# A change to a kernel

A Trainium2 kernel in raw Bass. Each change is traced through the code before it is run; then its result is given, and at the end why.

## The inputs

From the reference program:

~~~python
kernel_name = 'mk_cond_resid_d2_seqx_r8_403dd4'
~~~

The reference program's inputs, by name, type and shape:

~~~text
x: float32 [8, 128, 512]
itok_B_0_23: int32 [8]
itok_B_2_6: int32 [8]
L0_cond_W: float32 [512, 512]
L0_cond_b: float32 [512]
L0_cond_lora_As: float32 [32, 512, 16]
L0_cond_lora_Bs: float32 [32, 16, 512]
L1_cond_W_gate: float32 [1376, 512]
L1_cond_W_up: float32 [1376, 512]
L1_cond_W_down: float32 [512, 1376]
L1_cond_A_gate: float32 [1, 16, 16, 512]
L1_cond_B_gate: float32 [1, 16, 1376, 16]
L1_cond_A_up: float32 [1, 16, 16, 512]
L1_cond_B_up: float32 [1, 16, 1376, 16]
L1_cond_A_down: float32 [1, 16, 16, 1376]
L1_cond_B_down: float32 [1, 16, 512, 16]
~~~

## The kernel

This version passes the check below.

~~~python
from contextlib import ExitStack
import concourse.bass as bass
from concourse import mybir
P = 128
F32 = mybir.dt.float32
F32R = mybir.dt.float32r
I32 = mybir.dt.int32
ALU = mybir.AluOpType
ACT = mybir.ActivationFunctionType
SEQS, SEQ_LEN, H, F, RANK = 8, 128, 512, 1376, 16
SLOTS0, SLOTS1 = 32, 16
TOKENS = SEQS * SEQ_LEN
HALF = TOKENS // 2
PAIRS = SEQS // 2
PAIR = 2 * SEQ_LEN
KT = H // P
FT = -(-F // P)
F_LAST = F - (FT - 1) * P
BLOCK = 4
BLOCKS = (FT - 1) // BLOCK
TAIL = FT - BLOCKS * BLOCK
BW = 2 * P
STAGE_A = KT // 2
STAGE_F = STAGE_A + 1
STAGE_BF = KT // 2
STAGE_BD = STAGE_BF + FT
C_MASK0, C_MASK1, C_SB, C_LB, C_ST, C_LT = 0, PAIR, 2 * PAIR, 2 * PAIR + 1, 2 * PAIR + 2, 2 * PAIR + 3
C_COLS = 2 * PAIR + 4
CREDIT = 2
WARM_UP = 14
def build(nc, xT, indices, w0T, bias, a0, b0, wgT, wuT, agu, bgu, wdT, ad, ad_last, bd, consts, outT):
    with ExitStack() as ctx:
        def sb(name, shape, dt=F32):
            return ctx.enter_context(nc.sbuf_tensor(name, shape, dt))
        def bank(name):
            return ctx.enter_context(nc.psum_tensor(name, [P, HALF], F32))
        def sem(name):
            return ctx.enter_context(nc.semaphore(name))
        b0_rows = nc.dram_tensor("b0_rows", (SEQS * RANK, H), F32, kind="Internal").ap()
        bgu_rows = nc.dram_tensor("bgu_rows", (SEQS * RANK, 2 * F), F32, kind="Internal").ap()
        bd_rows = nc.dram_tensor("bd_rows", (SEQS * RANK, H), F32, kind="Internal").ap()
        idx = sb("idx", [1, 2 * SEQS], I32)
        cst = sb("cst", [P, C_COLS])
        bias_sb = sb("bias_sb", [P, KT])
        x = sb("x", [P, KT, TOKENS])
        x1_hi = sb("x1_hi", [P, KT, TOKENS], F32R)
        x1_lo_sb = sb("x1_lo", [P, KT, TOKENS], F32R)
        act_hi = sb("act_hi", [P, BLOCK, TOKENS], F32R)
        act_lo = sb("act_lo", [P, BLOCK, TOKENS], F32R)
        raw_w = sb("raw_w", [P, 2, 2, KT, P])
        w_hi = sb("w_hi", [P, 2, 2, KT, P], F32R)
        w_lo = sb("w_lo", [P, 2, 2, KT, P], F32R)
        raw_agu = sb("raw_agu", [P, SEQS, 2, KT, RANK])
        raw_b = sb("raw_b", [P, 2, PAIRS, 2, P])
        b_x = sb("b_x", [P, 2, PAIRS, 2, P], F32R)
        raw_d = sb("raw_d", [P, 2, BLOCK, P])
        wd_hi = sb("wd_hi", [P, 2, BLOCK, P], F32R)
        wd_lo = sb("wd_lo", [P, 2, BLOCK, P], F32R)
        raw_a = sb("raw_a", [P, SEQS, BLOCK, RANK])
        a_x = sb("a_x", [P, BLOCK, 2, 2, 4 * RANK], F32R)
        t_low = sb("t_low", [P, PAIR])
        t_sum = sb("t_sum", [P, PAIR])
        t_gu = sb("t_gu", [P, PAIR])
        zeros = sb("zeros", [P, HALF], F32R)
        t_rep = sb("t_rep", [P, 2, 2, PAIR])
        t_x = sb("t_x", [P, PAIRS, PAIR], F32R)
        tgu_x = sb("tgu_x", [P, PAIRS, 2, PAIR], F32R)
        sil = sb("sil", [P, 2, HALF])
        act = sb("act", [P, 2, HALF])
        t_bank = [bank("t_bank0"), bank("t_bank1")]
        d_bank = [bank("d_bank0"), bank("d_bank1")]
        gu_bank = [[bank(f"gu_bank{h}{o}") for o in range(2)] for h in range(2)]
        wide = [gu_bank[0][0], gu_bank[0][1], gu_bank[1][0], gu_bank[1][1]]
        l0_bank = wide + [d_bank[0], d_bank[1], wide[0], wide[1]]
        tail_bank = [d_bank[0], d_bank[1]] + wide + [d_bank[0], d_bank[1]]
        idx_in, cst_in = sem("idx_in"), sem("cst_in")
        x_in = [sem(f"x_in{k}") for k in range(KT)]
        x_in_late = sem("x_in_late")
        w_in = [[sem(f"w_in{s}{o}") for o in range(2)] for s in range(2)]
        agu_in, a0_in, ad_in = sem("agu_in"), sem("a0_in"), sem("ad_in")
        b0_gathered, bgu_gathered, bd_gathered = sem("b0_gathered"), sem("bgu_gathered"), sem("bd_gathered")
        b_in = [sem("b_in0"), sem("b_in1")]
        d_in = [sem("d_in0"), sem("d_in1")]
        w_hi_ok, w_ok, w_free = sem("w_hi_ok"), sem("w_ok"), sem("w_free")
        w0_hi_ok, w0_ok = sem("w0_hi_ok"), sem("w0_ok")
        f_hi_ok, f_ok = sem("f_hi_ok"), sem("f_ok")
        b_hi_ok, b_ok = sem("b_hi_ok"), sem("b_ok")
        d_hi_ok, d_ok, d_free = sem("d_hi_ok"), sem("d_ok"), sem("d_free")
        a_hi_ok, a_ok, a_free = sem("a_hi_ok"), sem("a_ok"), sem("a_free")
        x_hi_ok, x_lo_dve, x_lo_pool = sem("x_hi_ok"), sem("x_lo_dve"), sem("x_lo_pool")
        t_psum_ok, t_step, t_rep_ok, t_hi_ok, t_ok = (
            sem("t_psum_ok"), sem("t_step"), sem("t_rep_ok"), sem("t_hi_ok"), sem("t_ok"))
        l0_ok, x1_ok, x1_hi_ok = sem("l0_ok"), sem("x1_ok"), sem("x1_hi_ok")
        x1_lo_dve, x1_lo_pool = sem("x1_lo_dve"), sem("x1_lo_pool")
        gate_ok, up_ok, silu_ok, act_ok = sem("gate_ok"), sem("up_ok"), sem("silu_ok"), sem("act_ok")
        act_hi_ok, act_lo_ok = sem("act_hi_ok"), sem("act_lo_ok")
        down_ok, added = sem("down_ok"), sem("added")
        zeros_ok, out_done = sem("zeros_ok"), sem("out_done")
        def cols(h):
            return slice(h * HALF, (h + 1) * HALF)
        def f32(ap):
            return ap.bitcast(F32)
        def w_in_count(s):
            return 16 * (s // 2 + 1 - (1 if s % 2 == STAGE_A % 2 else 0)) if s > STAGE_A else 16
        def f_in_count(b, j):
            return b * (16 * BLOCK // 2) + w_in_count(STAGE_F + j)
        def b_in_count(b, j):
            return b * (64 * BLOCK // 2) + 64 * ((STAGE_BF + j) // 2 + 1)
        def w_slot(j):
            return (STAGE_F + j) % 2
        def b_slot(j):
            return (STAGE_BF + j) % 2
        def agu_views(w, s):
            half, a, e = s // 4, s % 4 // 2, s % 2
            to = w[:, STAGE_A % 2, half, :, 64 * a:64 * a + 64].rearrange("p k (o e r) -> p k o e r", o=2, e=2)
            return to[:, :, :, e, :], raw_agu[:, s].rearrange("p o k r -> p k o r")
        def a_part(h, part):
            return a_x[:, :, h, part, :].rearrange("p k (s r) -> p k s r", s=SEQS // 2)
        def a_whole(h):
            return raw_a[:, h * SEQS // 2:(h + 1) * SEQS // 2].rearrange("p s k r -> p k s r")
        block = ctx.enter_context(nc.Block())
        @block.sync
        def _(sp):
            def load_x(k):
                sp.dma_start(x[:, k, cols(0)], xT[0, :, k]).then_inc(x_in[k], 16)
            def load_w0(s, outs=(0, 1)):
                for o in outs:
                    sp.dma_start(raw_w[:, s, o, :, :], w0T[2 * s + o]).then_inc(w_in[s][o], 16)
            def load_b(slot, rows, c0, width, done):
                for q in range(4):
                    src = rows[:, bass.ds(c0, width)].rearrange("(a p) f -> p a f", a=PAIRS)
                    dst = raw_b[32 * q:32 * q + 32, slot, :, :, :].rearrange("p a o f -> p a (o f)")
                    sp.dma_start(dst[:, :, 0:width], src).then_inc(done, 16)
            load_w0(0, (0,))
            load_x(1)
            load_x(3)
            sp.dma_start(idx[:, :], indices).then_inc(idx_in, 16)
            load_w0(0, (1,))
            load_w0(1)
            sp.dma_start(x[:, :, cols(1)], xT[1]).then_inc(x_in_late, 16)
            sp.wait_ge(idx_in, 16)
            slot0 = [sp.value_load(idx[0:1, s:s + 1], min_val=0, max_val=SLOTS0 - 1) for s in range(SEQS)]
            for s in range(SEQS):
                sp.dma_start(raw_a[:, s, :, :],
                             a0[bass.ds(slot0[s], 1)].rearrange("a p k r -> (a p) k r")).then_inc(a0_in, 16)
            for s in range(SEQS):
                sp.dma_start(b0_rows[s * RANK:(s + 1) * RANK, :],
                             b0[bass.ds(slot0[s], 1)].rearrange("a r f -> (a r) f")).then_inc(b0_gathered, 16)
            slot1 = [sp.value_load(idx[0:1, SEQS + s:SEQS + s + 1], min_val=0, max_val=SLOTS1 - 1)
                     for s in range(SEQS)]
            for s in range(2):
                sp.dma_start(raw_agu[:, s, :, :, :],
                             agu[bass.ds(slot1[s], 1)].rearrange("a p o k r -> (a p) o k r")).then_inc(agu_in, 16)
            sp.wait_ge(b0_gathered, 16 * SEQS)
            load_b(0, b0_rows, 0, BW, b_in[0])
            load_b(1, b0_rows, BW, BW, b_in[1])
            for s in range(2, SEQS):
                sp.dma_start(raw_agu[:, s, :, :, :],
                             agu[bass.ds(slot1[s], 1)].rearrange("a p o k r -> (a p) o k r")).then_inc(agu_in, 16)
            for s in range(SEQS):
                sp.dma_start(bgu_rows[s * RANK:(s + 1) * RANK, :],
                             bgu[bass.ds(slot1[s], 1)].rearrange("a r f -> (a r) f")).then_inc(bgu_gathered, 16)
            def load_f_w(b, j, width=P):
                t = b * BLOCK + j
                if j >= 2:
                    sp.wait_ge(f_ok, t - 1)
                else:
                    sp.wait_ge(w_ok, STAGE_A - j)
                for o, w in ((0, wgT), (1, wuT)):
                    src = w[:, bass.ds(t * P, width)].rearrange("(k p) f -> p k f", p=P)
                    sp.dma_start(raw_w[:, w_slot(j), o, :, 0:width], src).then_inc(w_in[w_slot(j)][o], 16)
            def load_f_b(b, j):
                t = b * BLOCK + j
                sp.wait_ge(b_ok, t + (STAGE_BF - 1))
                load_b(b_slot(j), bgu_rows, t * BW, BW, b_in[b_slot(j)])
            def load_last_f_b(t):
                slot = b_slot(t)
                sp.wait_ge(b_ok, t + (STAGE_BF - 1))
                for q in range(4):
                    for o in range(2):
                        src = bgu_rows[:, t * BW + o * F_LAST:t * BW + (o + 1) * F_LAST]
                        sp.dma_start(raw_b[32 * q:32 * q + 32, slot, :, o, 0:F_LAST],
                                     src.rearrange("(a p) f -> p a f", a=PAIRS)).then_inc(b_in[slot], 16)
            def load_down_a(b, tiles):
                tail = isinstance(b, int)
                whole = tiles - 1 if tail else tiles
                sp.wait_ge(a_ok, b + 1)
                for s in range(SEQS):
                    src = ad[bass.ds(slot1[s], 1), :, bass.ds(b * BLOCK, whole), :]
                    sp.dma_start(raw_a[:, s, 0:whole, :], src.rearrange("a p k r -> (a p) k r")).then_inc(ad_in, 16)
                    if tail:
                        src = ad_last[bass.ds(slot1[s], 1)].rearrange("a p r -> (a p) r")
                        sp.dma_start(raw_a[0:F_LAST, s, whole, :], src).then_inc(ad_in, 16)
            def load_down_w(b, ht, tiles):
                whole = tiles - 1 if isinstance(b, int) else tiles
                sp.wait_ge(d_ok, b * KT + (ht + 1))
                src = wdT[bass.ds(b * (BLOCK * P), whole * P), ht * P:(ht + 1) * P]
                sp.dma_start(raw_d[:, ht % 2, 0:whole, :],
                             src.rearrange("(k p) f -> p k f", p=P)).then_inc(d_in[ht % 2], 16)
                if whole < tiles:
                    sp.dma_start(raw_d[0:F_LAST, ht % 2, whole, :],
                                 wdT[F - F_LAST:F, ht * P:(ht + 1) * P]).then_inc(d_in[ht % 2], 16)
            load_f_w(0, 0)
            sp.wait_ge(bgu_gathered, 16 * SEQS)
            load_f_b(0, 0)
            load_f_w(0, 1)
            load_f_b(0, 1)
            for s in range(SEQS):
                sp.dma_start(bd_rows[s * RANK:(s + 1) * RANK, :],
                             bd[bass.ds(slot1[s], 1)].rearrange("a r f -> (a r) f")).then_inc(bd_gathered, 16)
            with sp.Fori(0, BLOCKS) as b:
                load_f_w(b, 2)
                load_f_b(b, 2)
                load_f_w(b, 3)
                load_f_b(b, 3)
                load_down_a(b, BLOCK)
                load_down_w(b, 0, BLOCK)
                load_down_w(b, 1, BLOCK)
                load_f_w(b, 4)
                load_f_b(b, 4)
                load_down_w(b, 2, BLOCK)
                load_down_w(b, 3, BLOCK)
                load_f_w(b, 5)
                load_f_b(b, 5)
            load_f_w(BLOCKS, 2, F_LAST)
            load_last_f_b(FT - 1)
            load_down_a(BLOCKS, TAIL)
            for ht in range(2):
                load_down_w(BLOCKS, ht, TAIL)
            sp.wait_ge(bd_gathered, 16 * SEQS)
            for o in range(KT // 2):
                sp.wait_ge(b_ok, STAGE_BD + o - 1)
                load_b((STAGE_BD + o) % 2, bd_rows, o * BW, BW, b_in[(STAGE_BD + o) % 2])
                load_down_w(BLOCKS, 2 + o, TAIL)
            for ht in range(KT):
                for h in range(2):
                    sp.wait_ge(added, CREDIT + BLOCKS * 2 * KT + 2 * ht + h + 1)
                    sp.dma_start(outT[ht, :, cols(h)], x[:, ht, cols(h)]).then_inc(out_done, 16)
            sp.wait_ge(out_done, 16 * 2 * KT)
        @block.scalar
        def _(eng):
            eng.sem_inc(silu_ok, CREDIT)
            for k in (0, 2):
                eng.dma_start(x[:, k, cols(0)], xT[0, :, k]).then_inc(x_in[k], 16)
            eng.dma_start(cst[:, :], consts).then_inc(cst_in, 16)
            eng.dma_start(bias_sb[:, :], bias).then_inc(cst_in, 16)
            eng.wait_ge(zeros_ok, 1)
            eng.activation(act[0:1, 0, 0:2], f32(zeros[0:1, 0:2]), ACT.Silu)
            def round_to(out, in_, scale=1.0):
                return eng.activation(out, in_, ACT.Copy, scale=scale)
            def x_hi(h, k):
                eng.wait_ge(x_in_late if h else x_in[k], 16)
                round_to(act_hi[:, k, cols(h)], x[:, k, cols(h)]).then_inc(x_hi_ok, 1)
            def b_hi_part(slot):
                round_to(b_x[:, slot], raw_b[:, slot], cst[:, C_SB:C_SB + 1]).then_inc(b_hi_ok, 1)
            def a_hi_part():
                for h in range(2):
                    last = round_to(a_part(h, 0), a_whole(h))
                last.then_inc(a_hi_ok, 1)
            def t_hi_part(n, out, in_):
                eng.wait_ge(t_rep_ok, n)
                round_to(out, in_, cst[:, C_ST:C_ST + 1]).then_inc(t_hi_ok, 1)
            def x1_hi_part(h, ot):
                eng.wait_ge(x1_ok, h * KT + ot + 1)
                round_to(x1_hi[:, ot, cols(h)], x[:, ot, cols(h)]).then_inc(x1_hi_ok, 1)
            eng.wait_ge(w_in[0][0], 16)
            round_to(w_hi[:, 0, 0], raw_w[:, 0, 0]).then_inc(w0_hi_ok, 1)
            for k in range(KT):
                x_hi(0, k)
            eng.wait_ge(w_in[0][1], 16)
            round_to(w_hi[:, 0, 1], raw_w[:, 0, 1]).then_inc(w_hi_ok, 1)
            eng.wait_ge(w_in[1][0], 16)
            eng.wait_ge(w_in[1][1], 16)
            round_to(w_hi[:, 1], raw_w[:, 1]).then_inc(w_hi_ok, 1)
            for k in range(KT):
                x_hi(1, k)
            eng.wait_ge(a0_in, 16 * SEQS)
            a_hi_part()
            eng.wait_ge(cst_in, 32)
            for s in range(2):
                eng.wait_ge(b_in[s], 64)
                b_hi_part(s)
            for h in range(2):
                t_hi_part(h + 1, t_x[:, 2 * h:2 * h + 2, :], t_rep[:, 0])
            for ot in range(KT):
                x1_hi_part(0, ot)
            eng.wait_ge(agu_in, 16 * SEQS)
            eng.wait_ge(w_free, 1)
            for s in range(SEQS):
                dst, src = agu_views(w_hi, s)
                last = round_to(dst, src)
            last.then_inc(w_hi_ok, 1)
            for ot in range(KT):
                x1_hi_part(1, ot)
            def f_hi(b, j, more=0):
                for o in range(2):
                    eng.wait_ge(w_in[w_slot(j)][o], f_in_count(b, j))
                if j == 1:
                    eng.wait_ge(t_psum_ok, 4)
                else:
                    eng.wait_ge(w_free, b * BLOCK + (STAGE_A + max(j - 1, 0)))
                round_to(w_hi[:, w_slot(j)], raw_w[:, w_slot(j)]).then_inc(f_hi_ok, 1)
                b_f_hi(b, j, more)
            def b_f_hi(b, j, more=0):
                eng.wait_ge(b_in[b_slot(j)], b_in_count(b, j) + more)
                if j >= 2:
                    eng.wait_ge(up_ok, b * (2 * BLOCK) + 2 * j)
                b_hi_part(b_slot(j))
            def a_d_hi(b, landed):
                eng.wait_ge(ad_in, landed)
                eng.wait_ge(a_free, b + 1)
                a_hi_part()
            def d_hi_part(b, ht, landed):
                eng.wait_ge(d_in[ht % 2], landed)
                if ht >= 2 and isinstance(b, int):
                    eng.wait_ge(d_free, ht - 1)
                elif ht >= 2:
                    eng.wait_ge(down_ok, b * (2 * KT) + (2 * ht - 2))
                round_to(wd_hi[:, ht % 2], raw_d[:, ht % 2]).then_inc(d_hi_ok, 1)
            def gate_tile(b, j, rows):
                for h in range(2):
                    n = 2 * (b * BLOCK + j) + h
                    eng.wait_ge(gate_ok, n + 1)
                    eng.wait_ge(act_ok, n + 1)
                    eng.activation(sil[0:rows, h], gu_bank[h][0][0:rows], ACT.Silu).then_inc(silu_ok, 1)
                for h in range(2):
                    n = 2 * (b * BLOCK + j) + h
                    eng.wait_ge(act_ok, CREDIT + n + 1)
                    round_to(act_hi[0:rows, j, cols(h)], act[0:rows, h]).then_inc(act_hi_ok, 1)
            f_hi(0, 0)
            for h in range(2):
                t_hi_part(3 + h, tgu_x[:, 2 * h:2 * h + 2, :, :],
                          t_rep[:, :, :, :].rearrange("p o a t -> p a o t"))
                if h == 0:
                    f_hi(0, 1)
            with eng.Fori(0, BLOCKS) as b:
                gate_tile(b, 0, P)
                f_hi(b, 2)
                gate_tile(b, 1, P)
                f_hi(b, 3)
                a_d_hi(b, 16 * SEQS * (b + 1))
                gate_tile(b, 2, P)
                f_hi(b, 4)
                for ht in range(2):
                    d_hi_part(b, ht, 32 * b + 16)
                gate_tile(b, 3, P)
                f_hi(b, 5)
                for ht in range(2, KT):
                    d_hi_part(b, ht, 32 * b + 32)
            extra = [64 if (STAGE_BD + o) % 2 == b_slot(TAIL - 1) else 0 for o in range(2)]
            gate_tile(BLOCKS, 0, P)
            f_hi(BLOCKS, 2, 64)
            a_d_hi(BLOCKS, 16 * SEQS * (BLOCKS + 2))
            d_hi_part(BLOCKS, 0, 32 * BLOCKS + 32)
            gate_tile(BLOCKS, 1, P)
            d_hi_part(BLOCKS, 1, 32 * BLOCKS + 32)
            b_f_hi(BLOCKS, TAIL, extra[0])
            gate_tile(BLOCKS, 2, F_LAST)
            b_f_hi(BLOCKS, TAIL + 1, extra[1])
            t_hi_part(5, t_x[:, 0:2, :], t_rep[:, 0])
            d_hi_part(BLOCKS, 2, 32 * BLOCKS + 64)
            t_hi_part(6, t_x[:, 2:4, :], t_rep[:, 0])
            d_hi_part(BLOCKS, 3, 32 * BLOCKS + 64)
        @block.vector
        def _(eng):
            eng.sem_inc(act_ok, CREDIT)
            eng.sem_inc(d_ok, CREDIT)
            eng.sem_inc(added, CREDIT)
            def minus(out, whole, hi):
                return eng.tensor_tensor(out, whole, f32(hi), ALU.subtract)
            def x_lo(n, k):
                eng.wait_ge(x_hi_ok, n)
                minus(act_lo[:, k, cols(0)], x[:, k, cols(0)], act_hi[:, k, cols(0)]).then_inc(x_lo_dve, 1)
            def b_lo_part(n, slot):
                eng.wait_ge(b_hi_ok, n)
                eng.scalar_tensor_tensor(out=b_x[:, slot].rearrange("p a o f -> p (a o f)"),
                                         in0=raw_b[:, slot].rearrange("p a o f -> p (a o f)"),
                                         scalar=cst[:, C_LB:C_LB + 1],
                                         in1=f32(b_x[:, slot].rearrange("p a o f -> p (a o f)")),
                                         op0=ALU.mult, op1=ALU.add).then_inc(b_ok, 1)
            def a_lo_part(n):
                eng.wait_ge(a_hi_ok, n)
                for h in range(2):
                    last = minus(a_part(h, 1), a_whole(h), a_part(h, 0))
                last.then_inc(a_ok, 1)
            steps = [0]
            def step(op):
                op.then_inc(t_step, 1)
                steps[0] += 1
            def all_steps():
                eng.wait_ge(t_step, steps[0])
            def t_summed(n, h, mask):
                eng.wait_ge(t_psum_ok, n)
                ps = t_bank[h]
                for a in range(2):
                    row, col = slice(32 * a, 32 * a + 32), slice(a * PAIR, (a + 1) * PAIR)
                    step(eng.tensor_copy(t_low[row, :], ps[64 + 32 * a:96 + 32 * a, col]))
                all_steps()
                for a in range(2):
                    row, col = slice(32 * a, 32 * a + 32), slice(a * PAIR, (a + 1) * PAIR)
                    step(eng.tensor_tensor(t_sum[row, :], ps[row, col], t_low[row, :], ALU.add))
                all_steps()
                for a in range(2):
                    row = slice(32 * a, 32 * a + 32)
                    for q in range(4):
                        last = eng.tensor_tensor(t_rep[32 * q:32 * q + 32, 0, a, :], t_sum[row, :],
                                                 cst[row, mask:mask + PAIR], ALU.mult)
                last.then_inc(t_rep_ok, 1)
            def t_gate_up(n, h):
                eng.wait_ge(t_psum_ok, n)
                for a in range(2):
                    col = slice(a * PAIR, (a + 1) * PAIR)
                    row = slice(64 * a, 64 * a + 64)
                    step(eng.tensor_tensor(t_gu[row, :], d_bank[h][row, col], cst[row, C_MASK1:C_MASK1 + PAIR],
                                           ALU.mult))
                all_steps()
                for a in range(2):
                    for o in range(2):
                        from_row = slice(64 * a + 32 * o, 64 * a + 32 * o + 32)
                        for q in range(4):
                            last = eng.tensor_copy(t_rep[32 * q:32 * q + 32, o, a, :], t_gu[from_row, :])
                last.then_inc(t_rep_ok, 1)
            def t_lo_part(n, out, in_):
                eng.wait_ge(t_hi_ok, n)
                eng.scalar_tensor_tensor(out=out, in0=in_, scalar=cst[:, C_LT:C_LT + 1], in1=f32(out),
                                         op0=ALU.mult, op1=ALU.add).then_inc(t_ok, 1)
            def t_lo_of_half(n, h):
                t_lo_part(n, t_x[:, 2 * h:2 * h + 2, :].rearrange("p a t -> p (a t)"),
                          t_rep[:, 0].rearrange("p a t -> p (a t)"))
            def x1_part(h, ot):
                eng.wait_ge(l0_ok, h * KT + ot + 1)
                eng.scalar_tensor_tensor(out=x[:, ot, cols(h)], in0=l0_bank[h * KT + ot][:, :],
                                         scalar=bias_sb[:, ot:ot + 1], in1=x[:, ot, cols(h)],
                                         op0=ALU.add, op1=ALU.add).then_inc(x1_ok, 1)
            eng.wait_ge(w0_hi_ok, 1)
            minus(w_lo[:, 0, 0], raw_w[:, 0, 0], w_hi[:, 0, 0]).then_inc(w0_ok, 1)
            x_lo(1, 0)
            x_lo(3, 2)
            eng.wait_ge(w_hi_ok, 1)
            minus(w_lo[:, 0, 1], raw_w[:, 0, 1], w_hi[:, 0, 1]).then_inc(w_ok, 1)
            eng.wait_ge(w_hi_ok, 2)
            minus(w_lo[:, 1], raw_w[:, 1], w_hi[:, 1]).then_inc(w_ok, 1)
            a_lo_part(1)
            b_lo_part(1, 0)
            b_lo_part(2, 1)
            for h in range(2):
                t_summed(h + 1, h, C_MASK0)
                t_lo_of_half(h + 1, h)
            def x1_lo(h, ot):
                eng.wait_ge(x1_hi_ok, h * KT + ot + 1)
                minus(x1_lo_sb[:, ot, cols(h)], x[:, ot, cols(h)], x1_hi[:, ot, cols(h)]).then_inc(x1_lo_dve, 1)
            for h in range(2):
                for ot in range(KT):
                    x1_part(h, ot)
                    if ot == 2:
                        x1_lo(h, 1)
                x1_lo(h, 3)
                if h == 0:
                    eng.wait_ge(w_hi_ok, STAGE_A + 1)
                    for s in range(SEQS):
                        hi, src = agu_views(w_hi, s)
                        dst, _ = agu_views(w_lo, s)
                        last = minus(dst, src, hi)
                    last.then_inc(w_ok, 1)
            def b_f_lo(b, j):
                b_lo_part(b * BLOCK + (STAGE_BF + j + 1), b_slot(j))
            def d_lo_part(b, ht):
                eng.wait_ge(d_hi_ok, b * KT + (ht + 1))
                minus(wd_lo[:, ht % 2], raw_d[:, ht % 2], wd_hi[:, ht % 2]).then_inc(d_ok, 1)
            def up_tile(b, j, rows):
                for h in range(2):
                    n = 2 * (b * BLOCK + j) + h
                    eng.wait_ge(up_ok, CREDIT + n + 1)
                    eng.wait_ge(silu_ok, CREDIT + n + 1)
                    eng.wait_ge(act_lo_ok, n + 1)
                    eng.tensor_tensor(act[0:rows, h], gu_bank[h][1][0:rows], sil[0:rows, h],
                                      ALU.mult).then_inc(act_ok, 1)
            def add_down(b, ht, banks):
                for h in range(2):
                    eng.wait_ge(down_ok, b * (2 * KT) + (2 * ht + h + 1))
                    eng.tensor_tensor(x[:, ht, cols(h)], banks[h][:, :], x[:, ht, cols(h)],
                                      ALU.add).then_inc(added, 1)
            b_f_lo(0, 0)
            for h in range(2):
                t_gate_up(3 + h, h)
                eng.wait_ge(t_hi_ok, 3 + h)
                for a in range(2):
                    last = eng.scalar_tensor_tensor(
                        out=tgu_x[:, 2 * h + a, :, :], in0=t_rep[:, :, a, :], scalar=cst[:, C_LT:C_LT + 1],
                        in1=f32(tgu_x[:, 2 * h + a, :, :]), op0=ALU.mult, op1=ALU.add)
                last.then_inc(t_ok, 1)
            b_f_lo(0, 1)
            with eng.Fori(0, BLOCKS) as b:
                up_tile(b, 0, P)
                b_f_lo(b, 2)
                up_tile(b, 1, P)
                b_f_lo(b, 3)
                a_lo_part(b + 2)
                up_tile(b, 2, P)
                b_f_lo(b, 4)
                d_lo_part(b, 0)
                d_lo_part(b, 1)
                up_tile(b, 3, P)
                b_f_lo(b, 5)
                for ht in range(KT):
                    add_down(b, ht, d_bank)
                    if ht + 2 < KT:
                        d_lo_part(b, ht + 2)
            up_tile(BLOCKS, 0, P)
            b_f_lo(BLOCKS, 2)
            a_lo_part(BLOCKS + 2)
            d_lo_part(BLOCKS, 0)
            up_tile(BLOCKS, 1, P)
            d_lo_part(BLOCKS, 1)
            b_f_lo(BLOCKS, TAIL)
            up_tile(BLOCKS, 2, F_LAST)
            b_f_lo(BLOCKS, TAIL + 1)
            for h in range(2):
                t_summed(5 + h, h, C_MASK1)
                t_lo_of_half(5 + h, h)
                d_lo_part(BLOCKS, 2 + h)
            for ht in range(KT):
                add_down(BLOCKS, ht, tail_bank[2 * ht:2 * ht + 2])
        @block.gpsimd
        def _(eng):
            eng.sem_inc(act_lo_ok, CREDIT)
            eng.memset(f32(zeros[:, :]), 0.0).then_inc(zeros_ok, 1)
            def minus(out, whole, hi):
                return eng.tensor_tensor(out, whole, f32(hi), ALU.subtract)
            for h, k in [(0, 1), (0, 3)] + [(1, k) for k in range(KT)]:
                eng.wait_ge(x_hi_ok, h * KT + k + 1)
                minus(act_lo[:, k, cols(h)], x[:, k, cols(h)], act_hi[:, k, cols(h)]).then_inc(x_lo_pool, 1)
            for h in range(2):
                for ot in (0, 2):
                    eng.wait_ge(x1_hi_ok, h * KT + ot + 1)
                    minus(x1_lo_sb[:, ot, cols(h)], x[:, ot, cols(h)],
                          x1_hi[:, ot, cols(h)]).then_inc(x1_lo_pool, 1)
            def f_lo(b, j):
                eng.wait_ge(f_hi_ok, b * BLOCK + (j + 1))
                minus(w_lo[:, w_slot(j)], raw_w[:, w_slot(j)], w_hi[:, w_slot(j)]).then_inc(f_ok, 1)
            def act_lo_tile(b, j, rows):
                for h in range(2):
                    eng.wait_ge(act_hi_ok, 2 * (b * BLOCK + j) + h + 1)
                    minus(act_lo[0:rows, j, cols(h)], act[0:rows, h],
                          act_hi[0:rows, j, cols(h)]).then_inc(act_lo_ok, 1)
            f_lo(0, 0)
            f_lo(0, 1)
            with eng.Fori(0, BLOCKS) as b:
                for j in range(BLOCK):
                    act_lo_tile(b, j, P)
                    f_lo(b, j + 2)
            act_lo_tile(BLOCKS, 0, P)
            f_lo(BLOCKS, 2)
            act_lo_tile(BLOCKS, 1, P)
            act_lo_tile(BLOCKS, 2, F_LAST)
        @block.tensor
        def _(eng):
            eng.sem_inc(up_ok, CREDIT)
            def split_product(out, hi, lo, in_hi, in_lo, start, stop=False):
                eng.matmul(out, hi, in_hi, start=start, stop=False)
                eng.matmul(out, hi, in_lo, start=False, stop=False)
                return eng.matmul(out, lo, in_hi, start=False, stop=stop)
            def wide_sum(out, slot, o, in_hi, in_lo, h, stop=False):
                for k in range(KT):
                    last = split_product(out, w_hi[:, slot, o, k, :], w_lo[:, slot, o, k, :],
                                         in_hi[:, k, cols(h)], in_lo[:, k, cols(h)], k == 0,
                                         stop and k == KT - 1)
                return last
            def lora(out, slot, o, t, h):
                for a in range(2):
                    last = eng.matmul(out[:, a * PAIR:(a + 1) * PAIR], b_x[:, slot, 2 * h + a, o, :],
                                      t[:, 2 * h + a, :], start=False, stop=a == 1)
                return last
            def l0_main(h, ot, taken=0):
                if taken:
                    eng.wait_ge(x1_ok, taken)
                return wide_sum(l0_bank[h * KT + ot][:, :], ot // 2, ot % 2, act_hi, act_lo, h)
            def project(out, h, n_k, start, first, k_rows=P, stop=True):
                for k in range(n_k):
                    if first is not None:
                        eng.wait_ge(act_lo_ok, first + 2 * k)
                    rows = slice(0, k_rows if k == n_k - 1 else P)
                    for v in (act_hi, act_lo):
                        last = eng.matmul(out, a_x[rows, k, h, :, :].rearrange("p v c -> p (v c)"),
                                          v[rows, k, cols(h)], start=start and k == 0 and v is act_hi,
                                          stop=stop and k == n_k - 1 and v is act_lo)
                return last
            def l0_lora(h, ot):
                return lora(l0_bank[h * KT + ot], ot // 2, ot % 2, t_x, h).then_inc(l0_ok, 1)
            eng.wait_ge(zeros_ok, 1)
            for _ in range(WARM_UP):
                eng.matmul(d_bank[0][:, :], zeros[:, 0:P], zeros[:, :], start=True, stop=True)
            eng.wait_ge(w0_ok, 1)
            for k in range(KT):
                if k % 2 == 0:
                    eng.wait_ge(x_lo_dve, k // 2 + 1)
                else:
                    eng.wait_ge(x_lo_pool, k // 2 + 1)
                split_product(l0_bank[0][:, :], w_hi[:, 0, 0, k, :], w_lo[:, 0, 0, k, :],
                              act_hi[:, k, cols(0)], act_lo[:, k, cols(0)], k == 0)
            eng.wait_ge(w_ok, 1)
            l0_main(0, 1)
            eng.wait_ge(w_ok, 2)
            l0_main(0, 2)
            l0_main(0, 3)
            eng.wait_ge(a_ok, 1)
            project(t_bank[0][:, :], 0, KT, True, None).then_inc(t_psum_ok, 1)
            eng.wait_ge(x_lo_pool, 2 + KT)
            project(t_bank[1][:, :], 1, KT, True, None).then_inc(t_psum_ok, 1)
            eng.sem_inc(a_free, 1)
            l0_main(1, 0)
            l0_main(1, 1).then_inc(w_free, 1)
            eng.wait_ge(b_ok, 2)
            eng.wait_ge(t_ok, 1)
            for ot in range(KT):
                l0_lora(0, ot)
            l0_main(1, 2, 1)
            l0_main(1, 3, 2).then_inc(w_free, 1)
            eng.wait_ge(t_ok, 2)
            for ot in range(KT):
                l0_lora(1, ot)
            for h in range(2):
                eng.wait_ge(x1_ok, KT + h + 1)
                eng.wait_ge(x1_lo_dve, (h + 1) * KT // 2)
                eng.wait_ge(x1_lo_pool, (h + 1) * KT // 2)
                if h == 0:
                    eng.wait_ge(w_ok, STAGE_A + 1)
                last = wide_sum(d_bank[h][:, :], STAGE_A % 2, h, x1_hi, x1_lo_sb, h, stop=True)
                last.then_inc(t_psum_ok, 1)
            for h in range(2):
                eng.matmul(t_bank[h][:, :], zeros[:, 0:P], zeros[:, :], start=True, stop=False)
            def f_tile(b, j, last_tile=False):
                width = F_LAST if last_tile else P
                t = b * BLOCK + j
                ws, bs = w_slot(j), b_slot(j)
                eng.wait_ge(f_ok, t + 1)
                for h in range(2):
                    n = 2 * t + h
                    for o in range(2):
                        eng.wait_ge((silu_ok, act_ok)[o], n + 1)
                        for k in range(KT):
                            last = split_product(gu_bank[h][o][0:width, :], w_hi[:, ws, o, k, 0:width],
                                                 w_lo[:, ws, o, k, 0:width], x1_hi[:, k, cols(h)],
                                                 x1_lo_sb[:, k, cols(h)], k == 0)
                    if h == 1:
                        last.then_inc(w_free, 1)
                    else:
                        eng.wait_ge(b_ok, t + (STAGE_BF + 1))
                    eng.wait_ge(t_ok, 3 + h)
                    for o in range(2):
                        for a in range(2):
                            last = eng.matmul(gu_bank[h][o][0:width, a * PAIR:(a + 1) * PAIR],
                                              b_x[:, bs, 2 * h + a, o, 0:width], tgu_x[:, 2 * h + a, o, :],
                                              start=False, stop=a == 1)
                        last.then_inc((gate_ok, up_ok)[o], 1)
            def down_sum(out, ht, h, n_k, k_rows=P, stop=True):
                for k in range(n_k):
                    rows = slice(0, k_rows if k == n_k - 1 else P)
                    last = split_product(out, wd_hi[rows, ht % 2, k, :], wd_lo[rows, ht % 2, k, :],
                                         act_hi[rows, k, cols(h)], act_lo[rows, k, cols(h)], k == 0,
                                         stop and k == n_k - 1)
                return last
            with eng.Fori(0, BLOCKS) as b:
                for j in range(BLOCK):
                    f_tile(b, j)
                eng.wait_ge(a_ok, b + 2)
                for n in range(2 * KT):
                    ht, h = n // 2, n % 2
                    if ht == 0:
                        last = project(t_bank[h][:, :], h, BLOCK, False, b * (2 * BLOCK) + (CREDIT + h + 1),
                                       stop=False)
                        if h == 1:
                            last.then_inc(a_free, 1)
                    if h == 0:
                        eng.wait_ge(d_ok, b * KT + (CREDIT + ht + 1))
                    eng.wait_ge(added, b * (2 * KT) + (n + 1))
                    down_sum(d_bank[h][:, :], ht, h, BLOCK).then_inc(down_ok, 1)
            for j in range(TAIL):
                f_tile(BLOCKS, j, j == TAIL - 1)
            eng.wait_ge(a_ok, BLOCKS + 2)
            def down_main(n):
                ht, h = n // 2, n % 2
                eng.wait_ge(d_ok, BLOCKS * KT + CREDIT + ht + 1)
                if n < 2:
                    project(t_bank[h][:, :], h, TAIL, False, BLOCKS * 2 * BLOCK + CREDIT + h + 1,
                            F_LAST).then_inc(t_psum_ok, 1)
                    eng.wait_ge(added, BLOCKS * 2 * KT + n + 1)
                elif n >= 6:
                    eng.wait_ge(added, BLOCKS * 2 * KT + CREDIT + n - 5)
                last = down_sum(tail_bank[n][:, :], ht, h, TAIL, F_LAST, stop=False)
                if h == 1:
                    last.then_inc(d_free, 1)
            def down_lora(n):
                ht, h = n // 2, n % 2
                if n < 2:
                    eng.wait_ge(t_ok, 5 + n)
                eng.wait_ge(b_ok, STAGE_BD + ht // 2 + 1)
                lora(tail_bank[n], (STAGE_BD + ht // 2) % 2, ht % 2, t_x, h).then_inc(down_ok, 1)
            for n, loras in enumerate([(), (), (), (), (0,), (1, 2), (3, 4, 5), (6, 7)]):
                down_main(n)
                for m in loras:
                    down_lora(m)
def kernel(x, itok_B_0_23, itok_B_2_6, L0_cond_W, L0_cond_b, L0_cond_lora_As, L0_cond_lora_Bs, L1_cond_W_gate,
           L1_cond_W_up, L1_cond_W_down, L1_cond_A_gate, L1_cond_B_gate, L1_cond_A_up, L1_cond_B_up,
           L1_cond_A_down, L1_cond_B_down):
    import numpy as np
    import concourse.bacc as bacc
    from concourse.bass_utils import run_bass_kernel_spmd
    def tiles(a):
        return a.reshape(a.shape[0], -1, P, a.shape[-1]).transpose(0, 2, 1, 3)
    p, t = np.arange(P), np.arange(PAIR)
    same = (p[:, None] % 32 // RANK == t[None, :] // SEQ_LEN).astype(np.float32)
    b_low, t_low = (p // 32 % 2).astype(np.float32), (p // 64).astype(np.float32)
    consts = np.concatenate([same * 2.0, same * 0.5, np.stack([1 - 2 * b_low, b_low, 1 - 2 * t_low, t_low], 1)],
                            axis=1).astype(np.float32)
    whole = (FT - 1) * P
    b_gate, b_up = (a[0].transpose(0, 2, 1) for a in (L1_cond_B_gate, L1_cond_B_up))
    b_gu = np.stack([b_gate[:, :, :whole].reshape(SLOTS1, RANK, FT - 1, P),
                     b_up[:, :, :whole].reshape(SLOTS1, RANK, FT - 1, P)], axis=3)
    b_last = np.stack([b_gate[:, :, whole:], b_up[:, :, whole:]], axis=2)
    arrays = {
        "xT": x.reshape(2, HALF, KT, P).transpose(0, 3, 2, 1),
        "indices": np.concatenate([itok_B_0_23, itok_B_2_6]).reshape(1, 2 * SEQS),
        "w0T": L0_cond_W.reshape(KT, P, KT, P).transpose(0, 3, 2, 1),
        "bias": L0_cond_b.reshape(KT, P).T,
        "a0": tiles(L0_cond_lora_As),
        "b0": L0_cond_lora_Bs,
        "wgT": L1_cond_W_gate.T,
        "wuT": L1_cond_W_up.T,
        "agu": np.stack([tiles(a[0].transpose(0, 2, 1)) for a in (L1_cond_A_gate, L1_cond_A_up)], axis=2),
        "bgu": np.concatenate([b_gu.reshape(SLOTS1, RANK, -1),
                               b_last.reshape(SLOTS1, RANK, -1)], axis=2),
        "wdT": L1_cond_W_down.T,
        "ad": tiles(L1_cond_A_down[0].transpose(0, 2, 1)[:, :whole]),
        "ad_last": L1_cond_A_down[0].transpose(0, 2, 1)[:, whole:],
        "bd": L1_cond_B_down[0].transpose(0, 2, 1),
        "consts": consts,
    }
    arrays = {name: np.ascontiguousarray(a) for name, a in arrays.items()}
    nc = bacc.Bacc("TRN2", target_bir_lowering=False, num_devices=1)
    ins = {name: nc.dram_tensor(name, a.shape, mybir.dt.from_np(a.dtype), kind="ExternalInput").ap()
           for name, a in arrays.items()}
    outT = nc.dram_tensor("outT", (KT, P, TOKENS), F32, kind="ExternalOutput").ap()
    build(nc, outT=outT, **ins)
    result = run_bass_kernel_spmd(nc, [arrays], core_ids=[0])
    return result.results[0]["outT"].reshape(H, TOKENS).T.reshape(SEQS, SEQ_LEN, H)
~~~

## The check

Each version is built for the chip and then run in the instruction-level simulator with its race detector on. The run must end, and the outputs must be finite and agree with the reference within bounds. A version can fail by a data race, a semaphore race, a deadlock, NaN or inf, wrong values, a read of memory that it has not written, or a refusal by the build. The simulator fills memory that was never written with NaN and refuses most reads of bytes that still belong to an earlier tile.

## Change 1, to the kernel above

~~~diff
--- before.py
+++ after.py
@@ -71,7 +71,7 @@
         d_bank = [bank("d_bank0"), bank("d_bank1")]
         gu_bank = [[bank(f"gu_bank{h}{o}") for o in range(2)] for h in range(2)]
         wide = [gu_bank[0][0], gu_bank[0][1], gu_bank[1][0], gu_bank[1][1]]
-        l0_bank = wide + [d_bank[0], d_bank[1], wide[0], wide[1]]
+        l0_bank = wide + [d_bank[0], d_bank[1], t_bank[1], t_bank[0]]
         tail_bank = [d_bank[0], d_bank[1]] + wide + [d_bank[0], d_bank[1]]
         idx_in, cst_in = sem("idx_in"), sem("cst_in")
         x_in = [sem(f"x_in{k}") for k in range(KT)]
@@ -83,6 +83,7 @@
         d_in = [sem("d_in0"), sem("d_in1")]
         w_hi_ok, w_ok, w_free = sem("w_hi_ok"), sem("w_ok"), sem("w_free")
         w0_hi_ok, w0_ok = sem("w0_hi_ok"), sem("w0_ok")
+        agu_hi_ok, agu_ok = sem("agu_hi_ok"), sem("agu_ok")
         f_hi_ok, f_ok = sem("f_hi_ok"), sem("f_ok")
         b_hi_ok, b_ok = sem("b_hi_ok"), sem("b_ok")
         d_hi_ok, d_ok, d_free = sem("d_hi_ok"), sem("d_ok"), sem("d_free")
@@ -134,7 +135,6 @@
             load_w0(0, (0,))
             load_x(1)
             load_x(3)
-            sp.dma_start(idx[:, :], indices).then_inc(idx_in, 16)
             load_w0(0, (1,))
             load_w0(1)
             sp.dma_start(x[:, :, cols(1)], xT[1]).then_inc(x_in_late, 16)
@@ -146,15 +146,12 @@
             for s in range(SEQS):
                 sp.dma_start(b0_rows[s * RANK:(s + 1) * RANK, :],
                              b0[bass.ds(slot0[s], 1)].rearrange("a r f -> (a r) f")).then_inc(b0_gathered, 16)
-            slot1 = [sp.value_load(idx[0:1, SEQS + s:SEQS + s + 1], min_val=0, max_val=SLOTS1 - 1)
-                     for s in range(SEQS)]
-            for s in range(2):
-                sp.dma_start(raw_agu[:, s, :, :, :],
-                             agu[bass.ds(slot1[s], 1)].rearrange("a p o k r -> (a p) o k r")).then_inc(agu_in, 16)
             sp.wait_ge(b0_gathered, 16 * SEQS)
             load_b(0, b0_rows, 0, BW, b_in[0])
             load_b(1, b0_rows, BW, BW, b_in[1])
-            for s in range(2, SEQS):
+            slot1 = [sp.value_load(idx[0:1, SEQS + s:SEQS + s + 1], min_val=0, max_val=SLOTS1 - 1)
+                     for s in range(SEQS)]
+            for s in range(SEQS):
                 sp.dma_start(raw_agu[:, s, :, :, :],
                              agu[bass.ds(slot1[s], 1)].rearrange("a p o k r -> (a p) o k r")).then_inc(agu_in, 16)
             for s in range(SEQS):
@@ -240,8 +237,9 @@
         @block.scalar
         def _(eng):
             eng.sem_inc(silu_ok, CREDIT)
-            for k in (0, 2):
-                eng.dma_start(x[:, k, cols(0)], xT[0, :, k]).then_inc(x_in[k], 16)
+            eng.dma_start(x[:, 0, cols(0)], xT[0, :, 0]).then_inc(x_in[0], 16)
+            eng.dma_start(idx[:, :], indices).then_inc(idx_in, 16)
+            eng.dma_start(x[:, 2, cols(0)], xT[0, :, 2]).then_inc(x_in[2], 16)
             eng.dma_start(cst[:, :], consts).then_inc(cst_in, 16)
             eng.dma_start(bias_sb[:, :], bias).then_inc(cst_in, 16)
             eng.wait_ge(zeros_ok, 1)
@@ -277,11 +275,11 @@
             eng.wait_ge(a0_in, 16 * SEQS)
             a_hi_part()
             eng.wait_ge(cst_in, 32)
+            t_hi_part(1, t_x[:, 0:2, :], t_rep[:, 0])
             for s in range(2):
                 eng.wait_ge(b_in[s], 64)
                 b_hi_part(s)
-            for h in range(2):
-                t_hi_part(h + 1, t_x[:, 2 * h:2 * h + 2, :], t_rep[:, 0])
+            t_hi_part(2, t_x[:, 2:4, :], t_rep[:, 0])
             for ot in range(KT):
                 x1_hi_part(0, ot)
             eng.wait_ge(agu_in, 16 * SEQS)
@@ -289,7 +287,7 @@
             for s in range(SEQS):
                 dst, src = agu_views(w_hi, s)
                 last = round_to(dst, src)
-            last.then_inc(w_hi_ok, 1)
+            last.then_inc(agu_hi_ok, 1)
             for ot in range(KT):
                 x1_hi_part(1, ot)
             def f_hi(b, j, more=0):
@@ -323,8 +321,6 @@
                     eng.wait_ge(gate_ok, n + 1)
                     eng.wait_ge(act_ok, n + 1)
                     eng.activation(sil[0:rows, h], gu_bank[h][0][0:rows], ACT.Silu).then_inc(silu_ok, 1)
-                for h in range(2):
-                    n = 2 * (b * BLOCK + j) + h
                     eng.wait_ge(act_ok, CREDIT + n + 1)
                     round_to(act_hi[0:rows, j, cols(h)], act[0:rows, h]).then_inc(act_hi_ok, 1)
             f_hi(0, 0)
@@ -389,9 +385,8 @@
                 steps[0] += 1
             def all_steps():
                 eng.wait_ge(t_step, steps[0])
-            def t_summed(n, h, mask):
+            def t_summed(n, ps, mask):
                 eng.wait_ge(t_psum_ok, n)
-                ps = t_bank[h]
                 for a in range(2):
                     row, col = slice(32 * a, 32 * a + 32), slice(a * PAIR, (a + 1) * PAIR)
                     step(eng.tensor_copy(t_low[row, :], ps[64 + 32 * a:96 + 32 * a, col]))
@@ -441,11 +436,13 @@
             eng.wait_ge(w_hi_ok, 2)
             minus(w_lo[:, 1], raw_w[:, 1], w_hi[:, 1]).then_inc(w_ok, 1)
             a_lo_part(1)
-            b_lo_part(1, 0)
-            b_lo_part(2, 1)
+            eng.wait_ge(cst_in, 32)
             for h in range(2):
-                t_summed(h + 1, h, C_MASK0)
+                t_summed(h + 1, t_bank[0], C_MASK0)
                 t_lo_of_half(h + 1, h)
+                if h == 0:
+                    b_lo_part(1, 0)
+                    b_lo_part(2, 1)
             def x1_lo(h, ot):
                 eng.wait_ge(x1_hi_ok, h * KT + ot + 1)
                 minus(x1_lo_sb[:, ot, cols(h)], x[:, ot, cols(h)], x1_hi[:, ot, cols(h)]).then_inc(x1_lo_dve, 1)
@@ -455,13 +452,6 @@
                     if ot == 2:
                         x1_lo(h, 1)
                 x1_lo(h, 3)
-                if h == 0:
-                    eng.wait_ge(w_hi_ok, STAGE_A + 1)
-                    for s in range(SEQS):
-                        hi, src = agu_views(w_hi, s)
-                        dst, _ = agu_views(w_lo, s)
-                        last = minus(dst, src, hi)
-                    last.then_inc(w_ok, 1)
             def b_f_lo(b, j):
                 b_lo_part(b * BLOCK + (STAGE_BF + j + 1), b_slot(j))
             def d_lo_part(b, ht):
@@ -516,7 +506,7 @@
             up_tile(BLOCKS, 2, F_LAST)
             b_f_lo(BLOCKS, TAIL + 1)
             for h in range(2):
-                t_summed(5 + h, h, C_MASK1)
+                t_summed(5 + h, t_bank[h], C_MASK1)
                 t_lo_of_half(5 + h, h)
                 d_lo_part(BLOCKS, 2 + h)
             for ht in range(KT):
@@ -531,6 +521,13 @@
                 eng.wait_ge(x_hi_ok, h * KT + k + 1)
                 minus(act_lo[:, k, cols(h)], x[:, k, cols(h)], act_hi[:, k, cols(h)]).then_inc(x_lo_pool, 1)
             for h in range(2):
+                if h == 1:
+                    eng.wait_ge(agu_hi_ok, 1)
+                    for s in range(SEQS):
+                        hi, src = agu_views(w_hi, s)
+                        dst, _ = agu_views(w_lo, s)
+                        last = minus(dst, src, hi)
+                    last.then_inc(agu_ok, 1)
                 for ot in (0, 2):
                     eng.wait_ge(x1_hi_ok, h * KT + ot + 1)
                     minus(x1_lo_sb[:, ot, cols(h)], x[:, ot, cols(h)],
@@ -571,9 +568,7 @@
                     last = eng.matmul(out[:, a * PAIR:(a + 1) * PAIR], b_x[:, slot, 2 * h + a, o, :],
                                       t[:, 2 * h + a, :], start=False, stop=a == 1)
                 return last
-            def l0_main(h, ot, taken=0):
-                if taken:
-                    eng.wait_ge(x1_ok, taken)
+            def l0_main(h, ot):
                 return wide_sum(l0_bank[h * KT + ot][:, :], ot // 2, ot % 2, act_hi, act_lo, h)
             def project(out, h, n_k, start, first, k_rows=P, stop=True):
                 for k in range(n_k):
@@ -602,20 +597,22 @@
             l0_main(0, 1)
             eng.wait_ge(w_ok, 2)
             l0_main(0, 2)
-            l0_main(0, 3)
             eng.wait_ge(a_ok, 1)
             project(t_bank[0][:, :], 0, KT, True, None).then_inc(t_psum_ok, 1)
+            l0_main(0, 3)
             eng.wait_ge(x_lo_pool, 2 + KT)
-            project(t_bank[1][:, :], 1, KT, True, None).then_inc(t_psum_ok, 1)
+            l0_main(1, 0)
+            eng.wait_ge(t_rep_ok, 1)
+            project(t_bank[0][:, :], 1, KT, True, None).then_inc(t_psum_ok, 1)
             eng.sem_inc(a_free, 1)
-            l0_main(1, 0)
             l0_main(1, 1).then_inc(w_free, 1)
+            l0_main(1, 2)
             eng.wait_ge(b_ok, 2)
             eng.wait_ge(t_ok, 1)
             for ot in range(KT):
                 l0_lora(0, ot)
-            l0_main(1, 2, 1)
-            l0_main(1, 3, 2).then_inc(w_free, 1)
+            eng.wait_ge(t_rep_ok, 2)
+            l0_main(1, 3).then_inc(w_free, 1)
             eng.wait_ge(t_ok, 2)
             for ot in range(KT):
                 l0_lora(1, ot)
@@ -624,7 +621,7 @@
                 eng.wait_ge(x1_lo_dve, (h + 1) * KT // 2)
                 eng.wait_ge(x1_lo_pool, (h + 1) * KT // 2)
                 if h == 0:
-                    eng.wait_ge(w_ok, STAGE_A + 1)
+                    eng.wait_ge(agu_ok, 1)
                 last = wide_sum(d_bank[h][:, :], STAGE_A % 2, h, x1_hi, x1_lo_sb, h, stop=True)
                 last.then_inc(t_psum_ok, 1)
             for h in range(2):
~~~

### Trace

1. The hunks in order:
- `l0_bank`: entries 6 and 7 move from `wide[0]`, `wide[1]` to `t_bank[1]`, `t_bank[0]`.
- New semaphores `agu_hi_ok`, `agu_ok`.
- SP: the `idx` load leaves SP; the `slot1` value loads and all `agu` loads move behind `load_b`.
- Scalar: issues the `idx` DMA between x tiles 0 and 2.
- Scalar: `t_hi_part(1)` goes before the two `b_hi_part` calls, `t_hi_part(2)` after them.
- Scalar: agu rounding increments `agu_hi_ok` instead of `w_hi_ok`.
- Scalar: the two loops of `gate_tile` merge.
- Vector: `t_summed` takes a bank; layer 0 uses `t_bank[0]` twice; new `cst_in` wait; `b_lo_part` calls go between halves; agu low parts removed; the late calls pass `t_bank[h]`.
- GpSimd: gains the agu low parts, incrementing `agu_ok`.
- PE: `l0_main` loses `taken`; layer 0 reordered; the `w_ok` wait becomes `agu_ok`.

2. SP and `idx`. `sp.wait_ge(idx_in, 16)` still precedes the first `value_load`, and the Scalar DMA is issued before any Scalar wait. Sixteen is the full increment of the one DMA on `idx_in`, which the Trainium skill's DMA page makes the proof that all data landed. The later `slot1` loads read the same landed row. `agu_in` is waited only at 16*8 = 128, so splitting or merging its DMAs changes no meaning. The first use of `slot1` is now the `agu` loop, directly after its definition.

3. Could the second projection overwrite `t_bank[0]` while Vector reads it? PE runs `project(t_bank[0], 0)` giving `t_psum_ok` 1, then `l0_main(0, 3)` into `wide[3]` and `l0_main(1, 0)` into `d_bank[0]`, then `wait_ge(t_rep_ok, 1)`. Vector's `t_summed(1)` reads `ps` in the `t_low` copies and in the `t_sum` adds, each followed by `all_steps()`: counts 2 and 4. `t_rep_ok` is incremented only after those waits. The bank is free when PE passes, and `t_psum_ok` 2 then names the new contents.

4. `l0_main(1, 3)` also goes to `t_bank[0]`. It waits `t_rep_ok` 2, after `t_summed(2)` with step counts 6 and 8. `l0_main(1, 2)` goes to `t_bank[1]`, which has no user before it now. Its wait on `x1_ok` was for `wide[0]` and is not needed in the new bank.

5. Accumulation bits. Open groups when the first loras run: `wide[0..3]`, `d_bank[0]`, `d_bank[1]`, `t_bank[1]`, each in a bank of its own. The projections in `t_bank[0]` close with `stop=True` before `l0_main(1, 3)` starts there with `start` at k = 0. Per the Trainium skill's PSUM page a start clears only its own bank, so no partial sum is lost.

6. Do the zero matmuls into `t_bank[h]` race with `x1_part(1, 2)` and `x1_part(1, 3)`? The PE waits on `x1_ok` reach only KT + 2 = 6, while those reads are counts 7 and 8. But at h = 1 PE also waits `x1_lo_dve` 4. That comes from `x1_lo(1, 3)`, which waits `x1_hi_ok` 8; Scalar's eighth increment follows `x1_ok` 8. Both reads are complete, so the chain closes. The later `start=False` projections add onto banks the zero matmuls have initialised, as intended.

7. Is there a cycle in the layer 0 order? PE after `a_ok` 1: projection 0, then `x_lo_pool` 6, which needs `x_hi_ok` 8, all before `a_hi_part` on Scalar. Vector: `a_lo_part(1)`, `cst_in`, `t_summed(1)` on `t_psum_ok` 1, `t_rep_ok` 1. Scalar: `t_hi_part(1)` gives `t_hi_ok` 1, then `b_hi_part` twice. Vector: `t_ok` 1, `b_ok` 2, then `t_psum_ok` 2. PE needs only `t_rep_ok` 1 for projection 1, so this arrives. PE then meets `b_ok` 2 and `t_ok` 1, runs the four loras, and waits `t_rep_ok` 2, for which Vector needs nothing further from PE. `t_hi_part(2)` gives `t_hi_ok` 2 and hence `t_ok` 2. There is no cycle.

8. Buffers in that stretch. `t_summed(2)` rewrites `t_rep` only after `t_lo_part(1)` waited `t_hi_ok` 1, so Scalar's read has ended. Vector reads of `cst` formerly followed the b parts; `eng.wait_ge(cst_in, 32)` now covers mask and scalar columns, with both DMAs complete at 32. `bias_sb` is under the same count. `b_x` slot 0 is rewritten in `f_hi(0, 0)`; Scalar first passed `x1_ok` 8, which needs `l0_ok` 8, hence every layer 0 lora.

9. `w_free`. Count 1 is on `l0_main(1, 1)`, the last reader of weight slot 0. Count 2 is on `l0_main(1, 3)`, the last reader of slot 1; `l0_main(1, 2)` precedes it on PE, whose matmuls complete in order. `f_hi(0, 0)` uses slot (3 + 0) % 2 = 1 and waits 2. `f_hi(0, 1)` uses slot 0 and waits `t_psum_ok` 4. Both remain right.

10. agu low parts on GpSimd. Operands are `w_lo` slot 0, `raw_agu` and `w_hi` slot 0, all SBUF, with partition plus three free dims (k 4, o 2, r 16); `minus` there already subtracts F32R views. Who guards them? `agu_hi_ok` 1 follows Scalar's waits on `agu_in` 128 and `w_free` 1, so DMA data is present and PE has finished with `w_lo` slot 0. The eight views (half, a, e) cover 2 * 2 * 2 * 32 columns per k in total, the whole slot over both o values. The Q7 warning concerns partitions another core wrote; here each core reads its own.

11. Completion of those eight instructions. The increment sits on the last only. Each Q7 core does its shares in order, and the skill says completion of an instruction requires all eight cores, so the last done implies the earlier ones done. PE waits `agu_ok` 1 before the h = 0 wide sum. `f_hi(0, 1)` later overwrites `w_hi` slot 0 after `t_psum_ok` 4, which follows `agu_ok`.

12. GpSimd order: low parts (0,0), (0,2), agu, then (1,0), (1,2). Scalar order is x1_hi of half 0, agu, x1_hi of half 1. These agree; PE at h = 0 needs `x1_lo_pool` 2 and `agu_ok` 1. Did the removed `w_ok` 3 or `w_hi_ok` 3 serve others? SP waits `w_ok` 2 and 1 only, and Vector's third `w_hi_ok` wait went with its block.

13. `gate_tile`. At b = 0, j = 0, h = 0: SiLU raises `silu_ok` to 3, then Scalar waits `act_ok` 3. Vector needs `up_ok` 3, `silu_ok` 3, `act_lo_ok` 1 (credit 2). PE raises `up_ok` 3 at the end of h = 0 without needing SiLU of h = 1. Middle, n = 8: Vector needs `act_lo_ok` 9, credit plus 7 finished tiles, whose `act_hi_ok` Scalar already gave. Last tile, n = 21: PE's waits need `silu_ok` 22, credit plus 20, from earlier tiles. No hold-up appears.

14. Does the earlier write of `act_hi[:, j, cols(0)]` hit a down matmul of the previous block? It waits for act n, which needs `up_ok` for n, incremented by PE after that block's down sums. In-order matmuls close it. `sil[h]` is rewritten only at `act_ok` n + 1, after act n - 2 was computed from it.

15. Weighing: no unordered access, cycle or lost sum was met. The riskiest new access is the restart of `t_bank[0]` and `t_bank[1]` by the zero matmuls, closed by the `x1_lo_dve` wait at h = 1; next is the reuse of `t_bank[0]`, closed by the `t_rep_ok` waits. The forecast is that the version passes.

Verdict before the run: it passes the check (chance of passing: 91 in 100).

### Result

The version passed the check.

## Why change 1 passed

A near version failed with a data race:

~~~text
RaceCondition: Single-core race (core 0)
READ(cst) without proper synchronization with prior op WRITE(cst) that updates cst_in to 16, but this READ only waited on cst_in >= 0. The prior op is SDMA packets on HWDGE queue of Activation (qActDynamicHW) engines 0,1,2,3,4,5,6,7,8,9,10,11,12,13,14,15 (#3 on engine 0).
Prior Instruction I-725 : ACT DMACopy out=[dt.float32@cst_set:[[516, 128], [1, 516]]] in=[dt.float32@consts_set:[[516, 128], [1, 516]]] queue=qActDynamicHW mode=Copy oob_is_err=True cce_op=AluOpType.bypass single_packet=False ant_dge_precooked=True  update:S[cst_in]+=16
[cut]
~~~

From that version to this one:

~~~diff
--- before.py
+++ after.py
@@ -322,6 +322,4 @@
                     eng.wait_ge(act_ok, n + 1)
                     eng.activation(sil[0:rows, h], gu_bank[h][0][0:rows], ACT.Silu).then_inc(silu_ok, 1)
-                for h in range(2):
-                    n = 2 * (b * BLOCK + j) + h
                     eng.wait_ge(act_ok, CREDIT + n + 1)
                     round_to(act_hi[0:rows, j, cols(h)], act[0:rows, h]).then_inc(act_hi_ok, 1)
@@ -439,4 +437,5 @@
             minus(w_lo[:, 1], raw_w[:, 1], w_hi[:, 1]).then_inc(w_ok, 1)
             a_lo_part(1)
+            eng.wait_ge(cst_in, 32)
             for h in range(2):
                 t_summed(h + 1, t_bank[0], C_MASK0)
~~~

The new order moves Vector's first reads of `cst` ahead of `b_lo_part`. Previously `b_lo_part(1, 0)` waited on `b_hi_ok`, which Scalar raises only after `eng.wait_ge(cst_in, 32)`, so the mask and scalar reads were covered indirectly. Now `t_summed(1, t_bank[0], C_MASK0)` comes first. Its chain, `a_hi_ok`, `a_ok`, `t_psum_ok` 1, comes from `a_hi_part()`, which Scalar issues before its own `cst_in` wait, so nothing in that chain covers the constants.

The line that closes this is Vector's `eng.wait_ge(cst_in, 32)`. Two DMAs, `consts` and `bias`, add 16 each, so 32 means both have landed. The DMA page states the rule that only the full increment proves the data landed.

The near version lacks that wait. Its message names the `consts` DMA as the write, and a read that "only waited on cst_in >= 0". The reading instruction is cut off; it is likely the mask operand `cst[row, mask:mask + PAIR]` in `t_summed`. The merged loops in `gate_tile`, the other difference, touch no `cst`.

The bank reuse also holds: `t_rep_ok` 1 and 2 come after both PSUM reads of `t_bank[0]`, and `x1_lo_dve` 4 comes after the last `x1_part`; PE waits for it before both zero matmuls. Chip behaviour was not run.

The trace in hindsight. The forecast was right. Step 8 met the deciding point: Vector's `cst` reads formerly followed the b parts, and the `cst_in` wait at 32 now covers them. Steps 3, 4 and 6 close the bank reuse, steps 9 to 12 the weight slots, and step 13 the merged loop. Step 15 ranks the zero matmuls and `t_bank[0]` as riskiest and leaves out `cst`, where the near version broke. The pass agrees with the closings in steps 7 and 13 about cycles in the simulator; it settles nothing about the chip. No step rested on a left-out line.

To carry over. When a consumer's first read of a DMA-loaded tile is moved ahead of the step whose wait ordered it only through another engine, check that the new chain passes that engine's DMA wait or that the consumer waits for the full count itself.
